# Pacing of the expert-row scatters on the GpSimd queue in the last steps of the attention and router pipeline

A Trainium2 kernel in raw Bass, reviewed for correctness before it was run.

## The reference

~~~python
import numpy as np
import jax
import jax.numpy as jnp
def _softmax(x, axis=-1):
    return jax.nn.softmax(x, axis=axis)
def _gelu(x):
    return jax.nn.gelu(x, approximate=True)
def _silu(x):
    return jax.nn.silu(x)
def _sigmoid(x):
    return jax.nn.sigmoid(x)
def _layernorm(x, axis=-1, eps=1e-05):
    m = jnp.mean(x, axis=axis, keepdims=True)
    v = jnp.var(x, axis=axis, keepdims=True)
    return (x - m) / jnp.sqrt(v + eps)
def _scatter_add(tgt, idx, src, axis=0):
    return tgt.at[idx].add(src)
def _segment_sum(src, seg, n):
    return jax.ops.segment_sum(src, seg, n)
kernel_name = 'mk_seq_preln_d1_jaxref_r4_e22d92'
def setup_inputs(seed: int=0):
    np.random.seed(seed)
    _w = jnp.asarray
    def _L0_attn_setup():
        import jax, jax.numpy as jnp
        import numpy as np
        NUM_HEADS = 16
        EMBED_DIM = 256
        def _linear_attention(x, Wq, bq, Wk, bk, Wv, bv, Wo, bo):
            B, S, D = x.shape
            H = NUM_HEADS
            hd = D // H
            v = (x @ Wv + bv).reshape(B, S, H, hd)
            q = (x @ Wq + bq).reshape(B, S, H, hd)
            k = (x @ Wk + bk).reshape(B, S, H, hd)
            q = jax.nn.elu(q) + 1.0
            k = jax.nn.elu(k) + 1.0
            qT = q.transpose(1, 0, 2, 3)
            kT = k.transpose(1, 0, 2, 3)
            vT = v.transpose(1, 0, 2, 3)
            s0 = jnp.zeros((B, H, hd, hd), dtype=x.dtype)
            z0 = jnp.zeros((B, H, hd), dtype=x.dtype)
            def step(carry, qkv):
                s, z = carry
                q_i, k_i, v_i = qkv
                s = s + jnp.einsum('bhd,bhm->bhdm', k_i, v_i)
                z = z + k_i
                qs = jnp.einsum('bhd,bhdm->bhm', q_i, s)
                qz = jnp.einsum('bhd,bhd->bh', q_i, z)[..., None]
                return ((s, z), qs / (qz + 1e-06))
            (_, _), values = jax.lax.scan(step, (s0, z0), (qT, kT, vT))
            values = values.transpose(1, 0, 2, 3).reshape(B, S, D)
            return values @ Wo + bo
        key = jax.random.key(seed)
        ks = jax.random.split(key, 6)
        B, S, D = (4, 512, EMBED_DIM)
        sc = 1.0 / np.sqrt(D)
        return {'x': jax.random.normal(ks[0], (B, S, D), dtype=jnp.float32), 'mask': jnp.ones((B, S), dtype=jnp.int32), 'Wq': jax.random.normal(ks[1], (D, D), dtype=jnp.float32) * sc, 'bq': jnp.zeros((D,), dtype=jnp.float32), 'Wk': jax.random.normal(ks[2], (D, D), dtype=jnp.float32) * sc, 'bk': jnp.zeros((D,), dtype=jnp.float32), 'Wv': jax.random.normal(ks[3], (D, D), dtype=jnp.float32) * sc, 'bv': jnp.zeros((D,), dtype=jnp.float32), 'Wo': jax.random.normal(ks[4], (D, D), dtype=jnp.float32) * sc, 'bo': jnp.zeros((D,), dtype=jnp.float32)}
    _L0_attn_in = _L0_attn_setup()
    def _L0_ffn_setup():
        import jax, jax.numpy as jnp
        import numpy as np
        S, B, H, F, E, K = (512, 2, 256, 512, 8, 2)
        def _moe_forward(hidden_states, router_w, w1, b1, w2, b2):
            s, b, h = hidden_states.shape
            T = s * b
            x = hidden_states.reshape(T, h)
            logits = jnp.einsum('th,eh->te', x, router_w)
            topk_logits, topk_idx = jax.lax.top_k(logits, K)
            probs = jax.nn.softmax(topk_logits, axis=-1)
            combine = jnp.zeros((T, E), dtype=x.dtype)
            combine = combine.at[jnp.arange(T)[:, None], topk_idx].add(probs.astype(x.dtype))
            hmid = jnp.einsum('th,efh->etf', x, w1) + b1[:, None, :]
            hmid = jax.nn.gelu(hmid, approximate=False)
            y = jnp.einsum('etf,ehf->eth', hmid, w2) + b2[:, None, :]
            out = jnp.einsum('eth,te->th', y, combine)
            return out.reshape(s, b, h)
        key = jax.random.key(seed)
        ks = jax.random.split(key, 6)
        std = 0.02
        return {'hidden_states': jax.random.normal(ks[0], (S, B, H), dtype=jnp.float32), 'router_w': jax.random.normal(ks[1], (E, H), dtype=jnp.float32) * std, 'w1': jax.random.normal(ks[2], (E, F, H), dtype=jnp.float32) * (1.0 / np.sqrt(H)), 'b1': jnp.zeros((E, F), dtype=jnp.float32), 'w2': jax.random.normal(ks[3], (E, H, F), dtype=jnp.float32) * (1.0 / np.sqrt(F)), 'b2': jnp.zeros((E, H), dtype=jnp.float32)}
    _L0_ffn_in = _L0_ffn_setup()
    _d = {'L0_attn_x': _L0_attn_in['x'], 'L0_attn_mask': _L0_attn_in['mask'], 'L0_attn_Wq': _L0_attn_in['Wq'], 'L0_attn_bq': _L0_attn_in['bq'], 'L0_attn_Wk': _L0_attn_in['Wk'], 'L0_attn_bk': _L0_attn_in['bk'], 'L0_attn_Wv': _L0_attn_in['Wv'], 'L0_attn_bv': _L0_attn_in['bv'], 'L0_attn_Wo': _L0_attn_in['Wo'], 'L0_attn_bo': _L0_attn_in['bo'], 'L0_ffn_router_w': _L0_ffn_in['router_w'], 'L0_ffn_w1': _L0_ffn_in['w1'], 'L0_ffn_b1': _L0_ffn_in['b1'], 'L0_ffn_w2': _L0_ffn_in['w2'], 'L0_ffn_b2': _L0_ffn_in['b2']}
    _x0 = _d['L0_attn_x']
    _d['L0_attn_x'] = jax.random.normal(jax.random.fold_in(jax.random.key(seed), 1), (4, 2048, 256), dtype=_x0.dtype)
    del _x0
    return _d
def reference(L0_attn_x, L0_attn_mask, L0_attn_Wq, L0_attn_bq, L0_attn_Wk, L0_attn_bk, L0_attn_Wv, L0_attn_bv, L0_attn_Wo, L0_attn_bo, L0_ffn_router_w, L0_ffn_w1, L0_ffn_b1, L0_ffn_w2, L0_ffn_b2):
    def _L0_attn_ref(x, mask, Wq, bq, Wk, bk, Wv, bv, Wo, bo):
        import jax, jax.numpy as jnp
        import numpy as np
        NUM_HEADS = 16
        EMBED_DIM = 256
        def _linear_attention(x, Wq, bq, Wk, bk, Wv, bv, Wo, bo):
            B, S, D = x.shape
            H = NUM_HEADS
            hd = D // H
            v = (x @ Wv + bv).reshape(B, S, H, hd)
            q = (x @ Wq + bq).reshape(B, S, H, hd)
            k = (x @ Wk + bk).reshape(B, S, H, hd)
            q = jax.nn.elu(q) + 1.0
            k = jax.nn.elu(k) + 1.0
            qT = q.transpose(1, 0, 2, 3)
            kT = k.transpose(1, 0, 2, 3)
            vT = v.transpose(1, 0, 2, 3)
            s0 = jnp.zeros((B, H, hd, hd), dtype=x.dtype)
            z0 = jnp.zeros((B, H, hd), dtype=x.dtype)
            def step(carry, qkv):
                s, z = carry
                q_i, k_i, v_i = qkv
                s = s + jnp.einsum('bhd,bhm->bhdm', k_i, v_i)
                z = z + k_i
                qs = jnp.einsum('bhd,bhdm->bhm', q_i, s)
                qz = jnp.einsum('bhd,bhd->bh', q_i, z)[..., None]
                return ((s, z), qs / (qz + 1e-06))
            (_, _), values = jax.lax.scan(step, (s0, z0), (qT, kT, vT))
            values = values.transpose(1, 0, 2, 3).reshape(B, S, D)
            return values @ Wo + bo
        return _linear_attention(x, Wq, bq, Wk, bk, Wv, bv, Wo, bo)
    def _L0_ffn_ref(hidden_states, router_w, w1, b1, w2, b2):
        import jax, jax.numpy as jnp
        import numpy as np
        S, B, H, F, E, K = (512, 2, 256, 512, 8, 2)
        def _moe_forward(hidden_states, router_w, w1, b1, w2, b2):
            s, b, h = hidden_states.shape
            T = s * b
            x = hidden_states.reshape(T, h)
            logits = jnp.einsum('th,eh->te', x, router_w)
            topk_logits, topk_idx = jax.lax.top_k(logits, K)
            probs = jax.nn.softmax(topk_logits, axis=-1)
            combine = jnp.zeros((T, E), dtype=x.dtype)
            combine = combine.at[jnp.arange(T)[:, None], topk_idx].add(probs.astype(x.dtype))
            hmid = jnp.einsum('th,efh->etf', x, w1) + b1[:, None, :]
            hmid = jax.nn.gelu(hmid, approximate=False)
            y = jnp.einsum('etf,ehf->eth', hmid, w2) + b2[:, None, :]
            out = jnp.einsum('eth,te->th', y, combine)
            return out.reshape(s, b, h)
        return _moe_forward(hidden_states, router_w, w1, b1, w2, b2)
    x = L0_attn_x
    x = x + _L0_attn_ref(_layernorm(x, axis=-1), L0_attn_mask, L0_attn_Wq, L0_attn_bq, L0_attn_Wk, L0_attn_bk, L0_attn_Wv, L0_attn_bv, L0_attn_Wo, L0_attn_bo)
    x = x + _L0_ffn_ref(_layernorm(x, axis=-1), L0_ffn_router_w, L0_ffn_w1, L0_ffn_b1, L0_ffn_w2, L0_ffn_b2)
    return x
_drawn_inputs = setup_inputs
def setup_inputs(seed=0):
    import zlib
    import numpy as np
    out = dict(_drawn_inputs(seed))
    spreads = {'L0_attn_bq': (0.0, 1.462),
     'L0_attn_bk': (0.0, 2.0),
     'L0_attn_bv': (0.0, 0.1),
     'L0_attn_bo': (0.0, 0.1),
     'L0_ffn_b1': (0.0, 0.1),
     'L0_ffn_b2': (0.0, 0.1)}
    factors = {}
    for name, (base, spread) in spreads.items():
        noise = np.random.default_rng([zlib.crc32(name.encode()), seed]).standard_normal(out[name].shape)
        drawn = base * np.exp(spread * noise) if base else spread * noise
        out[name] = jnp.asarray(drawn.astype(out[name].dtype))
    for name, factor in factors.items():
        out[name] = (out[name] * factor).astype(out[name].dtype)
    return out
~~~

## The kernel before

This version passed the check below.

Parts that the change does not touch are left out, as marked.

~~~python
import math
from contextlib import ExitStack
import concourse.bass as bass
from concourse import mybir
F32, F16, BF16 = mybir.dt.float32, mybir.dt.float16, mybir.dt.bfloat16
I32, U32 = mybir.dt.int32, mybir.dt.uint32
ACT = mybir.ActivationFunctionType
ALU = mybir.AluOpType
AX = mybir.AxisListType
P = 128
B, S, D = 4, 2048, 256
H, HD = 16, 16
E, F = 8, 512
T = B * S
C = 128
STEPS = S // C
KC = D // P
VC = HD + 1
HC = H // KC
PAIRS = H // 2
STACK = 3 * 2 * HD
BIG = 60000.0
FC = F // P
MT = 256
CAP = T + MT
UNITS = (2 * T + E * (P - 1)) // P
FULL = 2 * T // MT
SINGLES = UNITS - 2 * FULL
SPLIT = (SINGLES + 1) // 2
PRE = 4
LEAD = PRE + SPLIT
NT = SPLIT + FULL
NS = SINGLES + FULL
DUMMY_UNITS = 4 * MT
DUMMY = E * CAP
ROWS = DUMMY + E * MT
ROW = D + 4
TOKEN, PROB1, PROB2, FIRST = range(D, ROW)
WS = 16.0
QS = 0.5
EPS = 1e-5
DEN_EPS = 1e-6 * QS * QS
C_IDENT, C_IOTA8, C_CAPS, C_TRI8, C_TILES = 0, 128, 136, 144, 208
C_POW, C_LN, C_PAD = 280, 284, 285
PADS = 2 * (E + 1)
C_TOKEN, C_END = C_PAD + PADS, C_PAD + PADS + STEPS * B
XB = 3
STACKED = 16 * 18
H_TRI, H_ONES, H_IDENT, H_END = 0, 128, 256, 384
B_IDENT, B_MASK, B_BLOCK, B_END = 0, P, P + C, P + C + KC * HC * VC
# ... lines 51 to 54 left out
def constants():
# ... lines 56 to 74 left out
    b[:, B_BLOCK:] = np.tile(np.repeat(by_pair(p)[:, None] // HD == np.arange(HC), VC, axis=1), (1, KC))
# ... lines 76 to 80 left out
def build(nc, x, wqkvo, bqk, bv, bo, rw, w1, b1, w2, b2, cf, ch, cb, cm, out):
    qk_dram = nc.dram_tensor("qk_parts", (2, 2, 4, P, B * C), F16, kind="Internal").ap()
    xg_dram = nc.dram_tensor("expert_in", (ROWS, ROW), F32, kind="Internal").ap()
    x_steps = x.rearrange("(b i p) d -> i p b d", b=B, p=C)
    out_steps = out[0:T].rearrange("(b i p) d -> i p b d", b=B, p=C)
    with ExitStack() as ctx:
        def sem(name):
            return ctx.enter_context(nc.semaphore(name))
        def sb(name, shape, dt, where=ctx):
            return where.enter_context(nc.sbuf_tensor(name, shape, dt))
        def ps(name):
            return ctx.enter_context(nc.psum_tensor(name, [P, 512], F32))
# ... lines 93 to 206 left out
        SUM, WOR, BOR, LGX0 = 0, 2 * E, 4 * E, 8 * E
        score_bank = lambda front, n: (pS + pF)[n] if not front else pS[n % 2]
        LOGITS, POS, COUNT = KC * C, KC * C + B * E, KC * C + 2 * B * E
        consts_in = sem("consts_in")
        cf_in = sem("cf_in")
        cb_in = sem("cb_in")
        CONSTS = 16 * 6
# ... lines 214 to 247 left out
        slot_done, base_set = sem("slot_done"), sem("base_set")
        scat_out = [sem("scat_out0"), sem("scat_out1")]
        tail_done, tail_out, tab = sem("tail_done"), sem("tail_out"), sem("tab")
        tab_ps, ready_set, lists_ready = sem("tab_ps"), sem("ready_set"), sem("lists_ready")
        TAB_SUMS, TAB = 33, 37
        RT = 11
        def front_of(j, c):
            return 2 * j + c, j + c // 2
        END = STEPS + 3
# ... lines 257 to 292 left out
        def halves(j, c):
            return 1 if is_split(j, c) and c == PRE else 2
        def slots(j, c):
            if is_split(j, c):
                p = c - PRE
                return [2 * p - 1 + h if p else 0 for h in range(halves(j, c))]
            return [SINGLES + c] if is_lead(j, c) else [2 * j + c + NS - NT]
        def parts(c):
            return halves(0, c) if is_split(0, c) else 1
        def parts_of(j, c):
            if is_lead(j, c):
# ... lines 304 to 319 left out
        def feature_rows(m, par):
            return qf[:, par, m] if m < 2 else kf[:, m - 2]
        def carry_wait(engine):
            engine.sem_inc(passed[engine.engine], 1)
        block = ctx.enter_context(nc.Block())
        @block.sync
        def _(sp):
# ... lines 327 to 335 left out
            def body(j, c, front=True, back=True):
# ... lines 337 to 340 left out
                def w2_load(e):
                    sp.wait_ge(*((sc_ps, 16 * STEPS) if e < E // 2 else (o_ps, 4 * STEPS)))
                    if e:
                        sp.wait_ge(w2_in, 16 * e)
# ... lines 345 to 353 left out
                if fr:
# ... lines 355 to 393 left out
                    if lead:
# ... lines 395 to 398 left out
                        stack_q(1)
                    else:
                        stack_q(0)
                        send(1)
# ... lines 403 to 437 left out
            def load(j, c):
                t, th = front_of(j, c)
                if not is_tile(j, c):
                    return
                size = P if is_split(j, c) else MT
                rows = [sp.value_load(table[0:1, 0, bass.ds(n, 1)], min_val=0, max_val=ROWS - size) for n in slots(j, c)]
                if c == 0:
                    sp.wait_ge(lists_ready, rows_ready)
                    sp.wait_ge(pads_out, 16 * (E + 1))
                    sp.wait_ge(scat_out[0], 128 * STEPS // 2)
                    sp.wait_ge(scat_out[1], odd_steps)
                if c == PRE:
                    sp.wait_ge(scat_out[1], 128 * STEPS // 2)
                    sp.wait_ge(tail_out, 16 * E)
                if c >= 2:
                    sp.wait_ge(gt_ps, t - 1)
                    sp.wait_ge(meta, t - 1)
                for h, row in enumerate(rows):
                    part = xg[:, c % 2, h:h + 1] if is_split(j, c) else xg[:, c % 2]
                    sp.dma_start(part, xg_dram[bass.ds(row, size), :].rearrange("(s p) d -> p s d", p=P)).then_inc(xg_in[c % 2], 16)
                if c == 1:
# ... lines 459 to 462 left out
        def _(pe):
# ... lines 464 to 470 left out
            def body(j, c, front=True, back=True):
# ... lines 472 to 496 left out
                def project(m):
# ... lines 498 to 505 left out
                    split3(pF[m % 2][:], lambda a, k: was[:, a, w, k, k0:k0 + P], lambda a, k: xT[:, a, k], KC,
                           ((0, 0), (1, 0), (0, 1)), (xT_lo, 2 * i + 2) if m == 0 else None).then_inc(qk_ps, 1)
                def values(n):
                    pe.wait_ge(qk_lin, 4 * i + 3 + n)
# ... lines 510 to 515 left out
                def k_rows(n):
                    if n == 0:
                        pe.wait_ge(qk_lo, 4 * s + 4)
                        if not first_s:
                            pe.wait_ge(ut_done, 4 * s)
                    else:
                        pe.wait_ge(kn_done, 2 * s + 1)
                    for a in range(2):
# ... lines 524 to 529 left out
                def scores(b, n):
# ... lines 531 to 537 left out
                    elif not (first_s and 4 * b + n < 2):
                        pe.wait_ge(sc_lo, g - 1 if fr or b == 0 else g - 3)
                    o = score_bank(fr, n)
                    nc.tensor.matmul(o[:].rearrange("p (h q) -> p h q", q=C)[:, :, 0:STACK], ident16, mask_first, start=True, stop=False,
# ... lines 542 to 548 left out
                def attend(b):
                    g = 4 * s + b
                    if first_s:
                        pe.wait_ge(zero_set, 1)
                    else:
                        pe.wait_ge(state_new, 4 * s - 3 + b)
                    if not (first_s and b == 0):
# ... lines 556 to 730 left out
            def tile(j, c):
                t, th = front_of(j, c)
                def hidden_layer():
                    p1 = (c + 1) % 2
                    experts = [pe.value_load(table[0:1, 1, bass.ds(n, 1)], min_val=0, max_val=E - 1) for n in slots(j, c + 1)]
                    width = P if is_split(j, c + 1) else MT
                    pe.wait_ge(gt_lo, t + 2)
                    if c == -1:
# ... lines 739 to 793 left out
        def _(act):
# ... lines 795 to 816 left out
            def body(j, c, front=True, back=True):
# ... lines 818 to 862 left out
                def v_high(i=i):
                    par = 0 if c == 1 and front else c % 2
                    act.wait_ge(v_done, 2 * i + 2)
                    if c >= 2:
# ... lines 867 to 877 left out
                def norm2_apply(b):
                    if b == 0:
                        act.wait_ge(ln2_sh, r + 1)
                        if c >= 4:
                            act.wait_ge(scat_out[c % 2], 128 * ((c - 2) // 2))
                    nc.scalar.activation(xn2[:, c % 2, b, 0:D], x1[:, b], ACT.Identity, bias=sh2[:, b:b + 1],
                                         scale=rs2[:, b:b + 1]).then_inc(xn2_done, 1)
# ... lines 885 to 1003 left out
            for e in range(E):
                row = act.value_load(tails_i[0:1, e:e + 1], min_val=0, max_val=ROWS - MT)
                if e < E - 1:
                    act.dma_start(xg_dram[bass.ds(row, P)], pads[:, 0]).then_inc(tail_out, 16)
                else:
                    act.dma_start(xg_dram[bass.ds(row, MT)].rearrange("(s p) d -> p s d", p=P), pads[:]).then_inc(tail_out, 16)
            def tile(j, c):
                t, _ = front_of(j, c)
                p1 = (c + 1) % 2
                def gelus():
                    experts = [act.value_load(table[0:1, 1, bass.ds(n, 1)], min_val=0, max_val=E - 1) for n in slots(j, c + 1)]
                    width = P if is_split(j, c + 1) else MT
                    if c + 1 >= 2:
                        act.wait_ge(g_lo, t)
# ... lines 1018 to 1047 left out
        def _(dve):
            V = nc.vector
# ... lines 1050 to 1078 left out
            def body(j, c, front=True, back=True):
                i, _ = front_of(j, c)
                s, _ = front_of(j, c - 1)
                r, rh = front_of(j, c - 2)
                q, qh = front_of(j, c - 3)
                fr, bk, ro, sc = front and real(j, c), back and real(j, c - 1), real(j, c - 2), real(j, c - 3)
                nx = front and real(j, c + 1)
                par, sp_, rp, qp = c % 2, (c - 1) % 2, c % 2, (c - 3) % 2
                def score_lo(b, n):
                    dve.wait_ge(sc_hi, 16 * s + 4 * b + n + 1)
# ... lines 1089 to 1094 left out
                def norm2_apply(b):
                    if b == 0:
                        dve.wait_ge(ln2_rs, r + 1)
                        if c >= 4:
                            dve.wait_ge(scat_out[rp], 128 * rh)
                    last_rows(rp, b)
                def norm2_shift():
# ... lines 1102 to 1161 left out
                def router_logits():
# ... lines 1163 to 1165 left out
                    if c >= 4:
                        dve.wait_ge(scat_out[rp], 128 * rh)
                    V.tensor_tensor(lga[:, rp], lga[:, rp], bor[:].unsqueeze(1).to_broadcast([P, B, E]), ALU.add).then_inc(lg_sum, 1)
                    dve.wait_ge(lg_sum, r + 1)
# ... lines 1170 to 1188 left out
                def row_data():
                    links[0] = 6
                    V.tensor_reduce(xn2[:, qp, :, TOKEN], cfs[:, bass.ds(q * B + C_TOKEN, B)].unsqueeze(2), AX.X, ALU.add)
                    dve.wait_ge(top_exp, 4 * q + 4)
                    link(q, V.tensor_reduce(pd[:], one_exp[:, :, 0:2], AX.X, ALU.add))
                    link(q, V.reciprocal(one_exp[:, :, 2], pd[:]))
                    V.tensor_reduce(xn2[:, qp, :, PROB1], one_exp[:, :, 2:3], AX.X, ALU.add)
                    V.tensor_reduce(xn2[:, qp, :, PROB2], one_exp[:, :, 1:3], AX.X, ALU.mult)
                def router_slots():
                    dve.wait_ge(pos_ps, q + 1)
# ... lines 1199 to 1203 left out
                    if c >= 5:
                        dve.wait_ge(scat_out[qp], 128 * qh)
                    with nc.allow_low_precision("whole numbers below 2**24"):
                        V.tensor_reduce(cur[:, qp], sel[:].rearrange("p b t e -> p (b t) e"), AX.X, ALU.add).then_inc(slot_done, 1)
                    link(q, V.tensor_tensor(base[:], pR[:, COUNT:COUNT + E], base[:], ALU.add))
                    assert links[0] == RT, links
# ... lines 1210 to 1343 left out
                if bk:
                    out_lo(s, 2)
                if ro and c != STEPS + 1:
                    router_logits()
                if bk:
                    attention(3)
                    state_part(3)
                    logit_part(s, 2)
                if c == STEPS:
                    residual(s, 2)
                    out_lo(s, 3)
                if ro and c != STEPS + 1:
                    router()
                if c == 1 and not front:
                    w1_low()
            norm1_stats(0)
            norm_moments(0, st1, mv1, ve1, (ln1_st, ln1_mv, ln1_ve))
            norm1_shift(0, first=True)
            dve.wait_ge(cf_in, 16)
            dve.wait_ge(consts_in, CONSTS)
            V.tensor_copy(base[:], cfs[:, C_CAPS:C_CAPS + E]).then_inc(base_set, 1)
            V.tensor_scalar(negb[:], bqks[:], -1.0, None, ALU.mult).then_inc(bias_prep, 1)
            V.tensor_scalar(linb[:], bqks[:], QS, None, ALU.mult).then_inc(bias_prep, 1)
            V.tensor_scalar(rwh[:, 0], rws[:], WS, None, ALU.mult).then_inc(rw_split, 1)
            dve.wait_ge(rw_split, 1)
            V.scalar_tensor_tensor(rwh[:, 1], rws[:], WS, rwh[:, 0], ALU.mult, ALU.subtract).then_inc(rw_split, 1)
            raw = kst[:, 1].bitcast(F32).rearrange("p b c -> p (b c)").rearrange("p (w k n) -> p w k n", w=4, k=KC)
            def attention_weight(w):
                dve.wait_ge(wsplit_hi, w + 1)
                V.scalar_tensor_tensor(was[:, 1, w], raw[:, w], WS, was[:, 0, w], ALU.mult, ALU.subtract).then_inc(wsplit_lo, 1)
            attention_weight(0)
            def w2_low(n):
                dve.wait_ge(w2_hi, n + 1)
                lot = lambda x: x.rearrange("p e f d -> p (e f d)")
                V.scalar_tensor_tensor(lot(w2s[:, 1, n * W2E:(n + 1) * W2E]), lot(w2raw[:, n * W2E:(n + 1) * W2E]), WS,
                                       lot(w2s[:, 0, n * W2E:(n + 1) * W2E]), ALU.mult, ALU.subtract).then_inc(w2_lo, 1)
            iterations(dve, body)
            done = [0]
            def count(ins):
                done[0] += 1
                ins.then_inc(tab, 1)
            def settle(later=0):
                dve.wait_ge(tab, done[0] - later)
            V.tensor_copy(tails_i[:], base[0:1]).then_inc(tail_done, 1)
            V.memset(upto_pair[:, 0:1], 0.0)
            dve.wait_ge(ready_set, 1)
            V.tensor_scalar(ready_i[:, 0:1], ready[:, 0:1], float(128 * STEPS // 2), None, ALU.add).then_inc(ready_set, 1)
            V.tensor_scalar(ready_i[:, 1:2], ready[:, 0:1], 1.0 / 128.0, 2.0, ALU.mult, ALU.add).then_inc(lists_ready, 1)
            units, raw_pairs, pair_row, pairs, lone_row, lone = [tiles_f[:, n] for n in range(1, 7)]
            count(V.tensor_tensor(tiles_f[:, 0], base[:], cfs[:, C_CAPS:C_CAPS + E], ALU.subtract))
            settle()
            count(V.tensor_scalar(tiles_i[:, 0], tiles_f[:, 0], float(P - 1), None, ALU.add))
            settle()
            count(V.tensor_scalar(tiles_i[:, 1], tiles_i[:, 0], int(math.log2(P)), None, ALU.logical_shift_right))
            count(V.tensor_scalar(tiles_i[:, 2], tiles_i[:, 0], int(math.log2(MT)), None, ALU.logical_shift_right))
            settle()
            count(V.tensor_copy(tiles_f[:, 1:3].rearrange("p a e -> p (a e)"), tiles_i[:, 1:3].rearrange("p a e -> p (a e)")))
            settle()
            tri = cfs[:, C_TRI8:C_TRI8 + E * E].rearrange("p (a b) -> p a b", a=E)
            count(V.tensor_tensor(upto, raw_pairs.unsqueeze(1).to_broadcast([P, E, E]), tri, ALU.mult))
            settle()
            count(V.tensor_reduce(upto_pair[:, 1:1 + E], upto, AX.X, ALU.add))
            settle()
            count(V.tensor_scalar(upto_pair[:, 1:1 + E], upto_pair[:, 1:1 + E], float(FULL), None, ALU.min))
            settle()
            count(V.tensor_tensor(pairs, upto_pair[:, 1:1 + E], upto_pair[:, 0:E], ALU.subtract))
            settle()
            count(V.scalar_tensor_tensor(lone, pairs, -2.0, units, ALU.mult, ALU.add))
            settle()
            count(V.tensor_reduce(ninth[:, 0:1], lone, AX.X, ALU.add))
            settle()
            count(V.tensor_scalar(ninth[:, 1:2], ninth[:, 0:1], float(SINGLES), None, ALU.is_gt))
            settle()
            count(V.tensor_tensor(lone[:, E - 1:E], lone[:, E - 1:E], ninth[:, 1:2], ALU.subtract))
            count(V.tensor_tensor(pairs[:, E - 1:E], pairs[:, E - 1:E], ninth[:, 1:2], ALU.add))
            count(V.tensor_tensor(upto_pair[:, E:E + 1], upto_pair[:, E:E + 1], ninth[:, 1:2], ALU.add))
            settle()
            count(V.tensor_tensor(upto, lone.unsqueeze(1).to_broadcast([P, E, E]), tri, ALU.mult))
            count(V.tensor_scalar(pair_row, pairs, -float(MT), float(CAP), ALU.mult, ALU.add))
            count(V.tensor_copy(uptos[:, 0:2], upto_pair[:, 1:1 + E].unsqueeze(1).to_broadcast([P, 2, E])))
            settle()
            count(V.tensor_reduce(uptos[:, 2], upto, AX.X, ALU.add))
            count(V.scalar_tensor_tensor(lone_row[:, 0:E - 1], pairs[:, 1:E], float(MT), pair_row[:, 0:E - 1], ALU.mult, ALU.add))
            count(V.tensor_scalar(lone_row[:, E - 1:E], pair_row[:, E - 1:E], float(DUMMY_UNITS), None, ALU.add))
            settle()
            number = cfs[:, C_TOKEN:C_TOKEN + 1]
            count(V.tensor_scalar(past[:, 0:3], uptos, number, None, ALU.is_le))
            count(V.scalar_tensor_tensor(lone_row, lone, -float(P), lone_row, ALU.mult, ALU.add))
            settle()
            count(V.tensor_tensor(past[:, 3:6], past[:, 0:3], tiles_f[:, 3:6], ALU.mult))
            settle()
            count(V.tensor_reduce(sums, past, AX.X, ALU.add))
            settle()
            count(V.scalar_tensor_tensor(to_turn[:, 4:5], sums[:, 0:1], float(E), sums[:, 4:5], ALU.is_lt, ALU.mult))
            count(V.scalar_tensor_tensor(to_turn[:, 1:2], pairs[:, 0:1], float(MT), sums[:, 5:6], ALU.mult, ALU.add))
            count(V.scalar_tensor_tensor(to_turn[:, 0:1], number, float(MT), sums[:, 3:4], ALU.mult, ALU.add))
            settle(2)
            count(V.tensor_scalar(first_i[:, 0:1], to_turn[:, 4:5], float(PRE), None, ALU.max))
            settle(2)
            count(V.scalar_tensor_tensor(to_turn[:, 1:2], number, float(P), to_turn[:, 1:2], ALU.mult, ALU.add))
            settle(1)
            count(V.tensor_scalar(first_i[:, 1:2], first_i[:, 0:1], 1, None, ALU.logical_shift_right))
            V.tensor_scalar(experts_wide, sums[:, 0:3:2].unsqueeze(2).to_broadcast([P, 2, P]), float(E - 1), None, ALU.min)
            settle()
            count(V.tensor_tensor(first_i[:, 2:3], first_i[:, 0:1], first_i[:, 1:2], ALU.subtract))
            V.tensor_scalar(to_turn[:, 3:4], first_i[:, 1:2], 32.0, float(added_of(0, LEAD - 1) - 16 * PRE), ALU.mult, ALU.add)
            settle()
            count(V.tensor_scalar(to_turn[:, 2:3], first_i[:, 2:3], 32.0, float(added_of(0, LEAD - 2) - 16 * PRE), ALU.mult, ALU.add))
            assert done[0] == TAB_SUMS, done
            for b in range(1, B):
                last_rows((STEPS - 1) % 2, b)
            dve.wait_ge(tab_ps, 1)
            count(V.tensor_copy(tile_expert[:], pA[:, 0:NS]))
            count(V.tensor_copy(table[:, 0], pA[0:1, 256:256 + NS]))
            count(V.tensor_copy(table[:, 1], pA[0:1, 0:NS]))
            count(V.tensor_copy(settled[:], pU[0:1, 0:2 * P].rearrange("p (a n) -> p a n", a=2)[:, :, 0:FULL]))
            settle()
            assert done[0] == TAB, done
            w2_low(0)
            w2_low(1)
            def tile(j, c):
                t, th = front_of(j, c)
                if is_tile(j, c + 2):
                    dve.wait_ge(gt_hi, t + 3)
                    n = halves(j, c + 2) * P
                    low_high = [x.rearrange("p (k n) -> p k n", k=KC)[:, :, 0:n] for x in (gT[:, c % 2, 1], rows_T[c % 2][:], gT[:, c % 2, 0])]
                    V.tensor_tensor(*low_high, ALU.subtract).then_inc(gt_lo, 1)
                if c < 0:
                    w2_low(c + 4)
                if is_tile(j, c + 1):
                    p1 = (c + 1) % 2
                    n = halves(j, c + 1) * P
                    dve.wait_ge(g_hi, t + 2)
                    V.tensor_tensor(ghl[:, p1, 1, :, 0:n], g[:, p1, :, 0:n], ghl[:, p1, 0, :, 0:n], ALU.subtract).then_inc(g_lo, 1)
                if is_tile(j, c + 2):
                    dve.wait_ge(xg_in[c % 2], loaded(j, c + 2))
                    if c + 2 >= 1:
                        dve.wait_ge(meta, t + 2)
                    ns = slots(j, c + 2)
                    for h, n in enumerate(ns):
                        mine = tile_expert[:, bass.ds(n, 1)]
                        rows = slice(h, h + 1) if is_split(j, c + 2) else slice(0, 2)
                        V.scalar_tensor_tensor(either[:, 0, rows], xg[:, c % 2, rows, FIRST], mine, xg[:, c % 2, rows, PROB1], ALU.is_equal,
                                               ALU.mult).then_inc(which, 1)
                        V.scalar_tensor_tensor(either[:, 1, rows], xg[:, c % 2, rows, FIRST], mine, xg[:, c % 2, rows, PROB2], ALU.not_equal,
                                               ALU.mult).then_inc(which, 1)
                    n = halves(j, c + 2)
                    V.tensor_copy(row_token[:, bass.ds(t + 2, 1), 0:n].rearrange("p t s -> p (t s)"), xg[:, c % 2, 0:n, TOKEN])
                    dve.wait_ge(which, which_of(j, c + 2))
                    V.tensor_tensor(row_prob[:, bass.ds(t + 2, 1), 0:n].rearrange("p t s -> p (t s)"), either[:, 0, 0:n], either[:, 1, 0:n],
                                    ALU.add).then_inc(meta, 1)
                if is_tile(j, c):
                    experts = [dve.value_load(table[0:1, 1, bass.ds(n, 1)], min_val=0, max_val=E - 1) for n in slots(j, c)]
                    dve.wait_ge(y_ps, t + 1)
                    if c == 0:
                        dve.wait_ge(b2_in, 16)
                    if c >= 2:
                        dve.wait_ge(added[c % 2], added_of(j, c - 2))
                    for h, e in enumerate(experts):
                        rows, n = (slice(h, h + 1), 1) if is_split(j, c) else (slice(0, 2), 2)
                        V.scalar_tensor_tensor(yt[:, c % 2, rows], y_bank[c % 2][:].rearrange("p (s d) -> p s d", s=2)[:, rows], 1.0 / WS,
                                               b2s[:, bass.ds(e, 1)].to_broadcast([P, n, D]), ALU.mult, ALU.add).then_inc(y_biased, 1)
                    dve.wait_ge(y_biased, biased_of(j, c))
                    for s in range(halves(j, c)):
                        weight = row_prob[:, bass.ds(t, 1), s:s + 1].rearrange("p t s -> p (t s)")
                        V.tensor_scalar(yt[:, c % 2, s], yt[:, c % 2, s], weight, None, ALU.mult).then_inc(y_done, 1)
            tiles(dve, tile)
        @block.gpsimd
        def _(pool):
            G = nc.gpsimd
            def rstd(i, ve, rs, made, done, power=cfs[:, C_POW:C_POW + B]):
                pool.wait_ge(made, i + 1)
                G.tensor_tensor(rs[:], ve[:], power, ALU.pow).then_inc(done, 1)
            def body(j, c, front=True, back=True):
                i, _ = front_of(j, c)
                s, _ = front_of(j, c - 1)
                r, _ = front_of(j, c - 2)
                q, qh = front_of(j, c - 3)
                fr, bk, ro, sc = front and real(j, c), back and real(j, c - 1), real(j, c - 2), real(j, c - 3)
                nx = front and real(j, c + 1)
                par, sp_, qp = c % 2, (c - 1) % 2, (c - 3) % 2
                def feature(m):
                    pool.wait_ge(qk_neg, 8 * i + 2 * m + 2)
                    pool.wait_ge(qk_lin, 4 * i + m + 1)
                    if c >= 2 and m == 0:
                        pool.wait_ge(o_ps, 4 * (i - 1))
                    G.tensor_tensor(feature_rows(m, par), et[:, m % 2], lt[:, m % 2], ALU.add).then_inc(qk_f, 1)
                def low(m):
                    pool.wait_ge(qk_hi, 4 * i + m + 1)
                    G.tensor_tensor(qkhl[:, m // 2, KC + m % KC], feature_rows(m, par), qkhl[:, m // 2, m % KC], ALU.subtract).then_inc(qk_lo, 1)
                def state_add(b):
                    g = 4 * s + b
                    pool.wait_ge(ut_done, g + 1)
                    pool.wait_ge(o_ps, g + 1)
                    sb_ = state[:, b].rearrange("p k n -> p (k n)")
                    G.tensor_tensor(sb_, sb_, ut[:, b % 2], ALU.add).then_inc(state_new, 1)
                def scatter_one(b, t):
                    if b == 0 and t == 0:
                        pool.wait_ge(slot_done, q + 1)
                        carry_wait(pool)
                    G.indirect_dma_start(xg_dram, bass.IndirectOffsetOnAxis(ap=cur[:, qp, 2 * b + t:2 * b + t + 1], axis=0),
                                         xn2[:, qp, b], None).then_inc(scat_out[qp], 16)
                def scatter(b):
                    if c == STEPS + 2:
                        pool.wait_ge(xn2_done, 4 * q + b + 1)
                    for t in range(2):
                        scatter_one(b, t)
                def v_low(i=i):
                    par = 0 if c == 1 and front else c % 2
                    pool.wait_ge(v_hi, i + 1)
                    G.tensor_tensor(vhl[:, par, 1].rearrange("p b n -> p (b n)"), v[:, par].rearrange("p b h c -> p (b h c)"),
                                    vhl[:, par, 0].rearrange("p b n -> p (b n)"), ALU.subtract).then_inc(v_lo, 1)
                def x_and_bias():
                    pool.wait_ge(xn_done, 4 * i + 4)
                    G.tensor_tensor(xs[:, i % XB], xs[:, i % XB], bos[:].unsqueeze(1).to_broadcast([P, B, D]), ALU.add).then_inc(xb_done, 1)
                if fr and c < 2:
                    if c == 0:
                        rstd(1, ve1, rs1, ln1_ve, ln1_rs)
                        x_and_bias()
                    else:
                        v_low(0)
                        x_and_bias()
                    return
                last = sc and c == STEPS
                single = sc and c < STEPS
                if fr:
                    x_and_bias()
                    feature(0)
                if ro:
                    rstd(r, ve2, rs2, ln2_ve, ln2_rs)
                if c == STEPS + 1:
                    scatter(0)
                if fr:
                    feature(1)
                    low(0)
                if single or last:
                    scatter_one(0, 0)
                if fr:
                    feature(2)
                    low(1)
                if bk:
                    state_add(0)
                if single or last:
                    scatter_one(0, 1)
                if fr:
                    feature(3)
                    low(2)
                    low(3)
                if single or last:
                    scatter_one(1, 0)
                if nx and c >= 2 or c == 1:
                    rstd(i + 1, ve1, rs1, ln1_ve, ln1_rs)
                if single:
                    scatter_one(1, 1)
                if sc and c == STEPS + 2:
                    scatter(0)
                if bk:
                    state_add(1)
                if last:
                    scatter_one(1, 1)
                if single or last:
                    scatter_one(2, 0)
                if bk:
                    state_add(2)
                if single or last:
                    scatter_one(2, 1)
                if last:
                    scatter_one(3, 0)
                if sc and c > STEPS:
                    scatter(1)
                    scatter(2)
                    scatter(3)
                if fr or c == 1:
                    v_low()
                if single:
                    scatter_one(3, 0)
                if bk:
                    state_add(3)
                if single or last:
                    scatter_one(3, 1)
                if c == 2:
                    pool.wait_ge(pads_set, 4)
                    for n in range(2):
                        G.dma_start(out[T + n * P:T + (n + 1) * P], pads[:, n, 0:D]).then_inc(added[n], ADDED0)
            G.memset(lg[:, 0, 0:B], -0.5).then_inc(pow_set, 1)
            pool.wait_ge(ones_set, 5)
            G.memset(qst[0:STACK, 0].bitcast(F32).rearrange("p a b c -> p (a b c)"), 0.0).then_inc(qst_zero, 1)
            pool.wait_ge(pow_set, 1)
            rstd(0, ve1, rs1, ln1_ve, ln1_rs, lg[:, 0, 0:B])
            pool.wait_ge(cf_in, 16)
            pool.wait_ge(consts_in, CONSTS)
            iterations(pool, body)
            def tile(j, c):
                t, _ = front_of(j, c)
                if not is_tile(j, c):
                    return
                if not is_lead(j, c):
                    even, odd = [pool.value_load(settled[0:1, n, bass.ds(t - SPLIT, 1)], min_val=added_of(0, LEAD - 2 + n),
                                                 max_val=ADDED0 + 16 * (NT + 1)) for n in range(2)]
                if c == 0:
                    pool.wait_ge(x1_out, 16 * STEPS)
                    pool.wait_ge(pads_out, 16 * (E + 1))
                    pool.wait_ge(spare_out, 16 * E)
                elif c >= 2:
                    pool.wait_ge(added[c % 2], added_of(j, c - 2))
                pool.wait_ge(meta, t + 1)
                n = halves(j, c)
                G.tensor_copy(to_token[:, c % 2, 0:n], row_token[:, bass.ds(t, 1), 0:n].rearrange("p t s -> p (t s)")).then_inc(token_copy, 1)
                if not is_lead(j, c):
                    pool.wait_ge(added[0], even)
                    pool.wait_ge(added[1], odd)
                elif c >= 1:
                    pool.wait_ge(added[(c - 1) % 2], added_of(j, c - 1))
                pool.wait_ge(token_copy, t + 1)
                pool.wait_ge(y_done, done_of(j, c))
                carry_wait(pool)
                for s in range(n):
                    if is_split(j, c) and s:
                        pool.wait_ge(added[c % 2], added_of(j, c) - 16)
                    G.indirect_dma_start(out, bass.IndirectOffsetOnAxis(ap=to_token[:, c % 2, s:s + 1], axis=0), yt[:, c % 2, s],
                                         None, compute_op=ALU.add).then_inc(added[c % 2], 16)
            pool.wait_ge(lists_ready, 1)
            pool.wait_ge(tail_out, 16 * E)
            pool.sem_inc(lists_ready, 1)
            pool.wait_ge(tab, TAB)
            tiles(pool, tile, 0)
            for n in range(2):
                pool.wait_ge(added[n], added_of(0, NT - 2 + n))
def kernel(**inputs):
    import numpy as np
    import concourse.bacc as bacc
    from concourse.bass_utils import run_bass_kernel_spmd
    a = {k.split("_", 2)[2]: np.asarray(val) for k, val in inputs.items()}
    f, h, b, m = constants()
    data = {
        "x": a["x"].reshape(T, D),
        "wqkvo": np.stack([by_pair(a["Wq"]), by_pair(a["Wk"]), a["Wv"], a["Wo"]]),
        "bqk": np.concatenate([by_pair(a["bq"]), by_pair(a["bk"])]).reshape(4, P).T,
        "bv": a["bv"].reshape(1, D),
        "bo": a["bo"].reshape(1, D),
        "rw": a["router_w"].T,
        "w1": a["w1"].reshape(E, F, KC, P).transpose(3, 0, 2, 1).reshape(P, E * KC * F),
        "b1": a["b1"].reshape(E * FC, P).T,
        "w2": a["w2"].reshape(E, D, FC, P).transpose(3, 0, 2, 1).reshape(P, E * FC * D),
        "b2": a["b2"].reshape(1, E * D),
        "cf": f,
        "ch": h,
        "cb": b.astype(mybir.dt.np(BF16)),
        "cm": m,
    }
    nc = bacc.Bacc("TRN2", target_bir_lowering=False, num_devices=1)
    arrays, args = {}, []
    for name, val in data.items():
        arrays[name] = np.ascontiguousarray(val)
        args.append(nc.dram_tensor(name, arrays[name].shape, mybir.dt.from_np(arrays[name].dtype), kind="ExternalInput").ap())
    args.append(nc.dram_tensor("out", (T + (E + 1) * MT, D), F32, kind="ExternalOutput").ap())
    build(nc, *args)
    got = run_bass_kernel_spmd(nc, [arrays], core_ids=[0])
    return got.results[0]["out"][0:T].reshape(B, S, D)
~~~

## The change

In the last three trips of the pipeline (`c >= STEPS`) the change keeps the GpSimd queue from piling up indirect scatters into `xg_dram`. Before each scatter, Pool waits until all but the latest one of the earlier scatters have finished, so about two are outstanding at a time. The first two scatters of a step look at the previous step's semaphore, and the other six look at their own. Other DMA traffic in the tail should then meet shorter queues.

~~~diff
--- before.py
+++ after.py
@@ -1540,8 +1540,14 @@
                 def scatter_one(b, t):
                     if b == 0 and t == 0:
                         pool.wait_ge(slot_done, q + 1)
                         carry_wait(pool)
+                    if c >= STEPS:
+                        n = 2 * b + t
+                        if n < 2:
+                            pool.wait_ge(scat_out[1 - qp], 128 * ((q + 1) // 2) - 16 * (1 - n))
+                        else:
+                            pool.wait_ge(scat_out[qp], 128 * qh + 16 * (n - 1))
                     G.indirect_dma_start(xg_dram, bass.IndirectOffsetOnAxis(ap=cur[:, qp, 2 * b + t:2 * b + t + 1], axis=0),
                                          xn2[:, qp, b], None).then_inc(scat_out[qp], 16)
                 def scatter(b):
                     if c == STEPS + 2:
~~~

## The check

The check is the build for the chip, then a run in the instruction-level simulator with its race detector on. The run must end, and the outputs must be finite and agree with the reference within bounds. The ways it can end:

A. it passes
B. a data race: two accesses to the same memory (SBUF, PSUM or DRAM) that nothing orders, a PSUM bank conflict among them
C. a semaphore race: a wait that different increments can meet, or an increment or clear that is not ordered with a wait and can change what the wait sees
D. deadlock or hang: instructions wait on each other for ever, whether the build finds the cycle, the simulator stops, or the run times out
E. NaN or inf turns up in an output or on the way
F. wrong values: finite, but they differ from the reference by more than the check allows
G. a read of memory that was never written or still holds another tile's data, or an access out of bounds
H. the build refuses the kernel: no space, an operand or instruction that the hardware rules do not allow, or a check of the builder such as low-precision accumulation
I. the chip stops the program with an error

## The review, before the run

**Arithmetic of the new waits.** The tail trips are c = 16, 17, 18, taking j as 0 there, so q = 13, 14, 15. Each step issues eight scatters of +16 on `scat_out[qp]`, which makes 128 per step.
- q = 13: qp = 1, qh = 6. `scat_out[1]` stands at 768 from steps 1 to 11. `scat_out[0]` reaches 896 from steps 0 to 12, and `128 * ((q + 1) // 2)` = 896.
- q = 14: qp = 0, qh = 7. The other semaphore totals 896, and the formula gives 896.
- q = 15: qp = 1, qh = 7. The other semaphore totals 1024, and the formula gives 1024.

The bases are right and every threshold is reachable from scatters already issued.

**Order of n.** For `last`, the calls run (0,0), (0,1), (1,0), (1,1), (2,0), (2,1), (3,0), (3,1). At c = 17 and 18, `scatter(0)` to `scatter(3)` give the same order. So n counts 0 to 7 in issue order.

**Deadlock.** Pool waits only for its own earlier DMAs, and those need nothing further from Pool. `slot_done` and `carry_wait` still come first. No cycle was found.

**Data.** The scatters still read `cur[:, qp]` and `xn2[:, qp, b]` behind `slot_done` and, at c = 18, `xn2_done`. The slots are rewritten only behind waits on `scat_out`: `dve.wait_ge(scat_out[rp], 128 * rh)`, `dve.wait_ge(scat_out[qp], 128 * qh)` and, on ScalarE, `act.wait_ge(scat_out[c % 2], 128 * ((c - 2) // 2))`. The final readers wait for full step totals on `scat_out`. The new waits add delay and remove no edge. No shape, dtype, bank or numeric result changes.

**Which increments meet each wait.** This is the doubtful part. Take c = 16, q = 13:
- n = 0 and n = 1 wait only on `scat_out[0]`, so both scatters go out on `scat_out[1]` with neither known to be finished.
- n = 2 waits for `128 * qh + 16 * (n - 1)` = 784. The count is 768, with 16 coming from scatter 0 and 16 from scatter 1, for a maximum of 800.
- Reaching 784 can mean sixteen from scatter 0, sixteen from scatter 1, or eight of each.

The same holds for each later n. The wait asks for n - 1 completions while n have been issued and only a weaker wait lies behind them. The n = 0 wait at total minus 16 has the same form: at c = 17 it asks `scat_out[1]` for 880 after all eight scatters of q = 13 were issued.

The Trainium skill's page "DMA: Bandwidth & Descriptors" says a DMA's sixteen increments come from engines that finish independently. It says two DMAs in flight on one semaphore can fill each other's count, and that sharing a queue does not order completion. The intended meaning, "all but the newest are done", is therefore not what the wait proves.

**How the rest of the kernel treats this.** The visible waits avoid the situation.
- `w2_load` waits `sp.wait_ge(w2_in, 16 * e)` before issuing the next load.
- `added`, `xg_in` and `scat_out` are split by parity and waited on at totals for a whole tile or step.
- `added_of(j, c) - 16` is waited on when only the first half has been issued on that semaphore, so it has one possible source.
- Step boundaries on `scat_out` are clean, because `router_slots` waits for the step two earlier before `slot_done` releases new scatters.

The added waits are the only visible ones taken inside a group of concurrent DMAs. No data hazard follows, so wrong values are unlikely. A race detector that checks which increments can satisfy a wait should object here.

The place that deserves least trust is `pool.wait_ge(scat_out[qp], 128 * qh + 16 * (n - 1))`, first at n = 2. It would pass only if the detector treats DMAs of one GpSimd queue as completing in order.

Chances: A 0.15, B 0.03, C 0.76, D 0.03, E 0.005, F 0.01, G 0.005, H 0.01, I 0.00.

Forecast: C.

## The result

The version failed with a semaphore race.

~~~text
SemaphoreRace: Pool (I-20016) waits for semaphore $189 scat_out0 >= 880, which can be met by Pool (I-19962) (incremented it to 784), Pool (I-19973) (incremented it to 800), Pool (I-19983) (incremented it to 816), Pool (I-19986) (incremented it to 832), Pool (I-19992) (incremented it to 848), Pool (I-19998) (incremented it to 864), Pool (I-20003) (incremented it to 880) and also by Pool (I-19973) (incremented it to 800), Pool (I-19983) (incremented it to 816), Pool (I-19986) (incremented it to 832), Pool (I-19992) (incremented it to 848), Pool (I-19998) (incremented it to 864), Pool (I-20003) (incremented it to 880), Pool (I-20009) (incremented it to 896): on hardware the wait may pass after either.
~~~

## The repair

A later version passed the same check. Against the failing version:

~~~diff
--- before.py
+++ after.py
@@ -1535,24 +1535,22 @@
                     g = 4 * s + b
                     pool.wait_ge(ut_done, g + 1)
                     pool.wait_ge(o_ps, g + 1)
                     sb_ = state[:, b].rearrange("p k n -> p (k n)")
                     G.tensor_tensor(sb_, sb_, ut[:, b % 2], ALU.add).then_inc(state_new, 1)
                 def scatter_one(b, t):
                     if b == 0 and t == 0:
                         pool.wait_ge(slot_done, q + 1)
                         carry_wait(pool)
-                    if c >= STEPS:
-                        n = 2 * b + t
-                        if n < 2:
-                            pool.wait_ge(scat_out[1 - qp], 128 * ((q + 1) // 2) - 16 * (1 - n))
-                        else:
-                            pool.wait_ge(scat_out[qp], 128 * qh + 16 * (n - 1))
+                    if c > STEPS and t == 0 and b:
+                        pool.wait_ge(scat_out[qp], 128 * qh + 32 * b)
+                    if c > STEPS and t == 0 and b == 0:
+                        pool.wait_ge(scat_out[1 - qp], 128 * ((q + 1) // 2))
                     G.indirect_dma_start(xg_dram, bass.IndirectOffsetOnAxis(ap=cur[:, qp, 2 * b + t:2 * b + t + 1], axis=0),
                                          xn2[:, qp, b], None).then_inc(scat_out[qp], 16)
                 def scatter(b):
                     if c == STEPS + 2:
                         pool.wait_ge(xn2_done, 4 * q + b + 1)
                     for t in range(2):
                         scatter_one(b, t)
                 def v_low(i=i):
                     par = 0 if c == 1 and front else c % 2
~~~

## Why

**The fault.** The new waits ask for part of what a group of concurrent scatters adds to one semaphore. Each `G.indirect_dma_start(...)` in `scatter_one` ends in `.then_inc(scat_out[qp], 16)`, and several can be in flight when Pool waits for a count below their sum. Such a count does not say which scatters have finished.

**The reported wait.** Trip c = 15 handles q = 12. It puts eight scatters on `scat_out[0]`, raising it from 128 * 6 = 768 to 896. `c >= STEPS` is false there, so nothing paces these eight among themselves.

At c = 16, q = 13 and qp = 1. The first scatter has n = 0, so the line

`pool.wait_ge(scat_out[1 - qp], 128 * ((q + 1) // 2) - 16 * (1 - n))`

becomes a wait for `scat_out[0]` >= 896 - 16 = 880. All eight scatters of q = 12 are already issued, and seven contributions are enough. The tool lists two such sets: the increments to 784 up to 880, and the increments to 800 up to 896. The second leaves out I-19962 and takes in I-20009. By count, I-19962 is the first and I-20009 the last scatter of q = 12, and I-20016 is the n = 0 wait of c = 16.

The base of 768 is not in doubt. Before q = 12, `router_slots` runs `dve.wait_ge(scat_out[qp], 128 * qh)`, which is 768, and then increments `slot_done`. Pool waits for that. This is why the message names scatters of one step only.

The n = 1 wait asks for the full 896 and has one meaning. For n from 2 to 7 the other branch, `128 * qh + 16 * (n - 1)`, asks for n - 1 contributions after n scatters were issued. At c = 16 and n = 2 that is 784 with up to 800 on the way. These waits have the same form as the reported one. The run names only the n = 0 wait, so a report on the others is not run.

**The repair.** Both new waits ask for the whole sum issued so far:
- `pool.wait_ge(scat_out[qp], 128 * qh + 32 * b)` comes before the pair of batch row b. By then 2 * b scatters of 16 have been issued in the step, which is exactly 32 * b.
- `pool.wait_ge(scat_out[1 - qp], 128 * ((q + 1) // 2))` drops the `- 16 * (1 - n)`. It asks for the previous step's full total, which is 896 at c = 17.

Each can be met in one way only, when every scatter issued on that semaphore has delivered all sixteen increments. This cures the fault and does not merely silence the detector: the wait now proves a definite fact. The price is a changed policy. At c = 17 and 18 scatters go out in pairs and each pair is drained before the next, where the failing version meant to keep the newest one running.

The condition `t == 0` puts the wait between pairs. At t = 1 the same threshold would only repeat what the wait at t = 0 had already established. Changing `c >= STEPS` to `c > STEPS` removes pacing from c = 16. The arithmetic does not require that: a wait for the full 896 on `scat_out[0]` at c = 16 would also have one meaning (not run).

**Not settled.** The repair was run as a whole, so no run shows what each line does alone. No timing is shown, so the value of pacing is unknown.

## On a chip

Harm to the data is unlikely: the version without these waits passed the same check, the visible final readers still wait for step totals, and the waits served only for pacing. The pacing itself would not be guaranteed on a chip, because the Trainium skill's page "DMA: Bandwidth & Descriptors" states that sixteen engines finish a DMA independently and that DMAs sharing a semaphore can fill each other's count. At 880 the sixteen missing increments could be spread over all eight scatters; this rests on that page and the code, not on a chip run.

## The review in hindsight

The forecast was right. The deciding step was to compare the threshold with what had been issued: "The wait asks for n - 1 completions while n have been issued". It was joined to the rule that DMAs in flight on one semaphore can fill each other's count. Checking reachability, bases and data separately kept the fault apart from a deadlock or a data race.

One real flaw is the place. The review named `pool.wait_ge(scat_out[qp], 128 * qh + 16 * (n - 1))`, "first at n = 2". In its example at c = 16 it used the n = 0 and n = 1 waits to show that nothing bounds `scat_out[1]`. It recognised the n = 0 form but set its example at c = 17.

The earliest ambiguous wait in code order is n = 0 at c = 16. It asks for 880 on `scat_out[0]` after c = 15 issued eight scatters up to 896. The review had already worked out that 896, and subtracting 16 * (1 - 0) there would have given the very number in the message.

## What to carry to other kernels

When a change adds a wait on a semaphore that several DMAs share, write down the sum of all increments that can have been issued on it, from any queue, by the time the wait passes, and compare it with the threshold. If the threshold is lower and no earlier wait settles the difference, the count does not say which DMAs have finished, even when one queue issued them all. Wait for the full sum issued so far, as the repair does. Begin at the first trip of a new condition, where the wait meets DMAs that the older, unpaced trips issued.
